# A change to a kernel

A Trainium2 kernel in raw Bass. Each change is traced through the code before it is run; then its result is given, and at the end why.

## The inputs

From the reference program:

~~~python
kernel_name = 'mk_adj_preln_d1_adj_r2_5e1ae0'
~~~

The reference program's inputs, by name, type and shape:

~~~text
x: float32 [32, 256, 512]
adj: float32 [32, 256, 256]
L0_gnn_n2e_q_w: float32 [512, 512]
L0_gnn_n2e_q_b: float32 [512]
L0_gnn_n2e_k_w: float32 [512, 512]
L0_gnn_n2e_k_b: float32 [512]
L0_gnn_n2e_v_w: float32 [512, 512]
L0_gnn_n2e_v_b: float32 [512]
L0_gnn_e2n_q_w: float32 [512, 512]
L0_gnn_e2n_q_b: float32 [512]
L0_gnn_e2n_k_w: float32 [512, 512]
L0_gnn_e2n_k_b: float32 [512]
L0_gnn_e2n_v_w: float32 [512, 512]
L0_gnn_e2n_v_b: float32 [512]
L0_gnn_norm1_g: float32 [512]
L0_gnn_norm1_b: float32 [512]
L0_gnn_norm2_g: float32 [512]
L0_gnn_norm2_b: float32 [512]
L0_gnn_norm3_g: float32 [512]
L0_gnn_norm3_b: float32 [512]
L0_gnn_ffn_w1: float32 [2048, 512]
L0_gnn_ffn_b1: float32 [2048]
L0_gnn_ffn_w2: float32 [512, 2048]
L0_gnn_ffn_b2: float32 [512]
~~~

## The kernel

This version passes the check below. Parts that the changes do not touch are left out, as marked.

~~~python
from contextlib import ExitStack
import concourse.bass as bass
from concourse import mybir
F32 = mybir.dt.float32
F32R = mybir.dt.float32r
BF16 = mybir.dt.bfloat16
ALU = mybir.AluOpType
ACT = mybir.ActivationFunctionType
AX_X = mybir.AxisListType.X
P = 128
B, N, D, H = 32, 256, 512, 8
HD = D // H
FF = 4 * D
DC = D // P
NT = N // P
PAIRS = H // 2
FT = FF // P
ROWS = 4 * P
RT = ROWS // P
PASSES = B * N // ROWS
SCALE = HD ** -0.5
LN_EPS = 1e-5
MASKED = -1e30
GROUPS = 8
BN_S, BN_A = 6, 2
BLOCK = 32
ROW_STEP = 4 * D
QUAD = 4
QUADS = H // QUAD
SIDE_PIECES = [
# ... lines 31 to 33 left out
SIDE_SPLITS = [([2], [3], [4]), ([5], [6, 7], [])]
END_PIECES = [([(2, 0), (2, 1), (3, 0)], [(3, 1)], []), ([], [(0, 0), (0, 1), (1, 0), (1, 1)], [])]
END_SPLITS = [([2], [3], []), ([], [0, 1], [])]
LAST_PIECES = [([(6, 1), (7, 0), (7, 1)], [], []), ([], [], [])]
LAST_SPLITS = [([6, 7], [], []), ([], [], [])]
BETWEEN_PIECES, BETWEEN_SPLITS = [(4, 0), (4, 1), (5, 0), (5, 1), (6, 0)], [4, 5]
TURNS = [(0, 0), (0, 1), (1, 0), (1, 1)]
SETUP_ORDER = [("w", 0), ("w", 1), ("g", 0), ("g", 1), ("w", 2), ("w", 3), ("g", 2), ("w", 4), ("g", 3), ("w", 5),
               ("g", 4), ("w", 6), ("g", 5), ("w", 7), ("g", 6), ("w", 8), ("g", 7), ("w", 9), ("w", 10), ("w", 11)]
COLUMN_VECTORS = ["n2e_q_b", "n2e_k_b", "e2n_q_b", "e2n_k_b", "norm1_g", "norm1_b"]
WEIGHTS = ["n2e_q_w", "n2e_k_w", "n2e_v_w", "e2n_q_w", "e2n_k_w", "e2n_v_w"]
def hold(engine, passed):
    engine.sem_inc(passed, 1)
class FeedWeights:
    PARTS = 8
    HALVES = 2 * PARTS
    SIZE = FF
    ORDER = [0, 2, 4, 6, 8, 9, 10, 1, 3, 11, 5, 7, 12, 13, 14, 15]
    FIRST = 4
    AT_QUADS_EDGES = {0: (0,), 1: (1, 2)}
    AT_QUADS_END = {1: (3,)}
    def __init__(self, nc, ctx, w1, w2):
        self.region = ctx.enter_context(nc.sbuf_tensor("matrices", [P, 2 * self.PARTS * self.SIZE], F32R))
        self.w1_dram, self.w2_dram = w1, w2
        self.staged = [ctx.enter_context(nc.semaphore(f"feed_staged{i}")) for i in range(4)]
        self.hi_ready = ctx.enter_context(nc.semaphore("feed_hi_ready"))
        self.lo_ready = ctx.enter_context(nc.semaphore("feed_lo_ready"))
    def place(self, i):
        if i < self.FIRST:
            return (1, 1) if i == 1 else (0, max(i, 1))
        return 2 + i % 2, (i - self.FIRST) // 2 + 1
    def count(self, m):
        return self.ORDER.index(m) + 1
    def words(self, start, count):
        return self.region[:, start:start + count]
    def half(self, m, lo):
        return self.words((2 * (m // 2) + lo) * self.SIZE + (m % 2) * (self.SIZE // 2), self.SIZE // 2)
    def source(self, m):
        n = m // 2
        if n < DC:
            return self.w1_dram[n * P:(n + 1) * P, (m % 2) * FF // 2:(m % 2 + 1) * FF // 2]\
                .rearrange("p (t d) -> p t d", t=2)
        first = (n - DC) * 4 * P + (m % 2) * 2 * P
        return self.w2_dram[first:first + 2 * P, :].rearrange("(f p) d -> p f d", p=P)
    def w1(self, lo, d, f):
        return self.words((2 * d + lo) * self.SIZE + f * P, P)
    def w2(self, lo, f):
        return self.words((2 * (DC + f // 4) + lo) * self.SIZE + (f % 4) * D, D)
def slot_of(att, batch):
    if att == 1 and isinstance(batch, int) and batch == 0:
        return 2
    if att == 2 and isinstance(batch, int) and batch == B - 1:
        return 1
    return att
class Half:
    def __init__(self, att, batch, par, pos, before=None, side=None, ahead=True, turn=None):
        self.att, self.batch, self.par, self.pos = att, batch, par, pos
        self.before, self.side, self.ahead, self.turn = before, side, ahead, turn
        self.head0 = pos * H
# ... lines 93 to 101 left out
class Side:
    def __init__(self, att, batch, par):
        self.att, self.batch, self.par = att, batch, par
        self.slot = slot_of(att, batch)
        if att == 1:
            self.index = max(2 * batch - 1, 0)
        else:
            self.index = 2 * B - 1 if batch == B - 1 else 2 * batch + 2
        self.first = (GROUPS - 2) * self.index - 2
        self.by_pe = self.index < 4 or self.index == 2 * B - 1
        self.turned = 2 * min(self.index, 4) if self.by_pe else 2 * (self.index - 4)
        self.late = self.index == 2 * B - 1
    def projection(self, j):
        if self.att == 1:
            return "qk"[j % 2], 2 * ((j - 2) // 2)
        return "qk"[j // 4], 2 * (j % 2)
def first_half(k, par, before=True, side=True, ahead=True):
    return Half(1, k, par, 2 * k - 1,
                before=Half(2, k - 2, par, 2 * k - 2) if before else None,
                side=Side(2, k - 1, 1 - par) if side else None, ahead=ahead,
                turn=Side(1, k + 1, 1 - par) if k + 1 < B else None)
def second_half(k, par, side=True, ahead=True):
    return Half(2, k, par, 2 * k + 2,
                before=Half(1, k + 1, 1 - par, 2 * k + 1),
                side=Side(1, k + 2, par) if side else None, ahead=ahead,
                turn=Side(2, k + 1, 1 - par) if k + 2 < B else None)
def last_half(end):
    return Half(2, B - 1, 1, 2 * B - 1, before=end, ahead=False)
def at_least(engine, semaphore, value):
    if isinstance(value, int) and value <= 0:
        return
    engine.wait_ge(semaphore, value)
class Rows:
    def __init__(self, nc, ctx):
        def sb(name, shape, dt=F32):
            return ctx.enter_context(nc.sbuf_tensor(name, shape, dt))
        def sem(name):
            return ctx.enter_context(nc.semaphore(name))
# ... lines 140 to 160 left out
        self.heads_part, self.heads_t = sb("heads_part", [P, N]), [sb(f"heads_t{i}", [P, N]) for i in range(2)]
        self.ident = sb("ident", [P, P])
        self.neg_half = sb("neg_half", [P, NT])
        self.inv_sums = sb("inv_sums", [P, NT, H])
# ... lines 165 to 168 left out
        self.heads_ps = [ctx.enter_context(nc.psum_tensor(f"heads_ps{i}", [P, 512], F32)) for i in range(2)]
# ... lines 170 to 188 left out
    def heads_across(self, act, h, p):
        pair = h.pos * PAIRS + p
        act.wait_ge(self.s_pv, h.head0 + 2 * p + 2)
        at_least(act, self.s_heads_t, pair)
        for a in range(2):
            own, other = slice(a * HD, (a + 1) * HD), slice((1 - a) * HD, (2 - a) * HD)
            last = act.activation(self.heads_part[own, :], self.heads_ps[p % 2][other, a * N:(a + 1) * N], ACT.Copy)
        last.then_inc(self.s_heads_part, 1)
    def heads_sum(self, dve, h, p):
        pair = h.pos * PAIRS + p
        dve.wait_ge(self.s_heads_part, pair + 1)
        at_least(dve, self.s_rows_ps, pair - 1)
        for a in range(2):
            own = slice(a * HD, (a + 1) * HD)
            last = dve.tensor_tensor(self.heads_t[p % 2][own, :], self.heads_ps[p % 2][own, a * N:(a + 1) * N],
                                     self.heads_part[own, :], ALU.add)
        last.then_inc(self.s_heads_t, 1)
    def transpose_heads(self, pe_eng, h, p):
        pair = h.pos * PAIRS + p
        pe_eng.wait_ge(self.s_heads_t, pair + 1)
        for t in range(NT):
            s = slice(t * P, (t + 1) * P)
            last = pe_eng.transpose(self.heads_ps[p % 2][:, s], self.heads_t[p % 2][:, s], self.ident[:, :])
        last.then_inc(self.s_rows_ps, 1)
    def head_rows(self, dve, h, p):
        pair = h.pos * PAIRS + p
        dve.wait_ge(self.s_inv, h.pos * QUADS + p // 2 + 1)
        dve.wait_ge(self.s_rows_ps, pair + 1)
        dve.tensor_tensor(self.rows[h.slot][:, p, :].rearrange("p (t a d) -> p t a d", t=NT, a=2),
                          self.heads_ps[p % 2][:, 0:NT * P].rearrange("p (t a d) -> p t a d", t=NT, a=2),
                          self.inv_sums[:, :, 2 * p:2 * p + 2].unsqueeze(3).to_broadcast([P, NT, 2, HD]), ALU.mult)\
            .then_inc(self.s_rows, 1)
    def residual(self, pool, h, src):
        pool.wait_ge(self.s_rows, (h.pos + 1) * PAIRS)
        for t in range(NT):
            r = self.rows[h.slot][:, :, t * P:(t + 1) * P]
            pool.wait_ge(self.s_biased, NT * h.pos + t + 1)
            add = pool.tensor_tensor(r, r, src[:, t, :].rearrange("p (c n) -> p c n", c=PAIRS), ALU.add)
        add.then_inc(self.s_res, 1)
    def row_moments(self, dve, h):
        dve.wait_ge(self.s_res, h.pos + 1)
        for t in range(NT):
            dve.bn_stats(self.row_stats[:, t, :], self.rows[h.slot][:, :, t * P:(t + 1) * P]).then_inc(self.s_row_stats, 1)
        for t in range(NT):
            dve.wait_ge(self.s_row_stats, h.pos * 2 * NT + t + 1)
            hold(dve, self.s_passed["dve"])
            dve.bn_aggr(self.row_mv[:, t, :], self.row_stats[:, t, :]).then_inc(self.s_row_stats, 1)
        dve.wait_ge(self.s_row_stats, (h.pos + 1) * 2 * NT)
        dve.tensor_scalar(self.row_var[:, :], self.row_mv[:, :, 1], LN_EPS, None, ALU.add).then_inc(self.s_row_var, 1)
    def row_power(self, pool, h):
        pool.wait_ge(self.s_row_var, h.pos + 1)
        pool.tensor_tensor(self.row_rstd[:, :], self.row_var[:, :], self.neg_half[:, :], ALU.pow)\
            .then_inc(self.s_row_rstd, 1)
    def normalise(self, pool, h):
        pool.wait_ge(self.s_row_rstd, h.pos + 1)
        for t in range(NT):
            r = self.rows[h.slot][:, :, t * P:(t + 1) * P]
            last = pool.tensor_scalar(r, r, self.row_mv[:, t, 0:1], self.row_rstd[:, t:t + 1], ALU.subtract, ALU.mult)
        last.then_inc(self.s_ln, 1)
    def z_turn(self, dve, r, c):
        if c == 0:
            dve.wait_ge(self.s_z_blocks, (r + 1) * 16 * (P // BLOCK))
        dve.transpose(self.z_t[:, c, :], self.z_blocks[:, c, :]).then_inc(self.s_z_turned, 1)
    def z_raw(self, act, r, c):
        act.wait_ge(self.s_z_turned, r * DC + c + 1)
        act.activation(self.z_t[:, c, :], self.z_t[:, c, :], ACT.Identity, bias=self.bias2_c[:, c:c + 1],
                       scale=self.gain2_c[:, c:c + 1]).then_inc(self.s_z_raw, 1)
    def z_split(self, engine, r, c):
        engine.wait_ge(self.s_z_raw, r * DC + c + 1)
        engine.tensor_copy(self.z_t_hi[:, c, :], self.z_t[:, c, :]).then_inc(self.s_z_hi, 1)
        engine.wait_ge(self.s_z_hi, r * DC + c + 1)
        engine.tensor_tensor(self.z_t_lo[:, c, :], self.z_t[:, c, :], self.z_t_hi[:, c, :].bitcast(F32), ALU.subtract)\
            .then_inc(self.s_z_lo, 1)
    def store_node(self, sp, half, node_rows):
        sp.wait_ge(self.s_ln, half.pos + 1)
        hold(sp, self.s_passed["sp"])
        for t in range(NT):
            sp.dma_start(node_rows[bass.ds(half.batch * N + t * P, P), :].rearrange("p (c n) -> p c n", c=PAIRS),
                         self.rows[half.slot][:, :, t * P:(t + 1) * P]).then_inc(self.s_node, 16)
        sp.wait_ge(self.s_node, (half.batch + 1) * 16 * NT)
        hold(sp, self.s_passed["sp"])
def attention_part(nc, x, adj, adj_t, w, columns, bv1_row, bv2_row, peeled_rows, node_rows, ff_columns, feed, late):
    with ExitStack() as ctx:
        def sb(name, shape, dt=F32):
            return ctx.enter_context(nc.sbuf_tensor(name, shape, dt))
        def ps(name):
            return ctx.enter_context(nc.psum_tensor(name, [P, 512], F32))
        def sem(name):
            return ctx.enter_context(nc.semaphore(name))
        taken = [0]
        def place(chunks, width):
            start = taken[0]
            taken[0] += chunks * width
            return feed.words(start, chunks * width).rearrange("p (c n) -> p c n", c=chunks)
# ... lines 283 to 299 left out
        shared = (nc.sbuf_base + 31) // 32 * 32
        probs = sb("probs", [P, QUAD, NT, N])
        assert nc.sbuf_base == shared + 4 * QUAD * NT * N
        probs_t_hi = sb("probs_t_hi", [P, QUAD, NT, N], F32R)
        probs_t_lo = nc.alloc_sbuf_tensor_at("probs_t_lo", [P, QUAD, NT, N], F32R, offset=shared)
        late.rows[2] = sb("rows2", [P, PAIRS, NT * P])
        rows, heads_ps, inv_sums, ident, neg_half = late.rows, late.heads_ps, late.inv_sums, late.ident, late.neg_half
        bv_row = {a: sb(f"bv{a}_row", [P, D]) for a in (1, 2)}
        col = {n: sb(f"{n}_col", [P, DC]) for n in COLUMN_VECTORS}
        neg_max = sb("neg_max", [P, QUAD, NT])
        sums = {a: sb(f"sums{a}", [P, NT, H]) for a in (1, 2)}
        x_stats, x_mv = sb("x_stats", [P, NT, BN_S]), sb("x_mv", [P, NT, BN_A])
        x_var, x_rstd, x_shift = (sb(n, [P, NT]) for n in ("x_var", "x_rstd", "x_shift"))
        bias_parts = sb("bias_parts", [P, 2 * DC])
        quad_ps = [ps(f"quad_ps{i}") for i in range(QUAD)]
        proj_ps = [ps(f"proj_ps{i}") for i in range(2)]
        feed_stage = [pe[0][:, :, :].rearrange("p t d -> p (t d)"), blocks[:, :, :].rearrange("p c n -> p (c n)")]
        s_columns = sem("columns_loaded")
        s_bv = sem("value_biases_loaded")
        s_stage = [sem(f"weights_staged{i}") for i in range(2)]
        s_w_hi = sem("weights_hi")
        s_w_lo = sem("weights_lo")
        s_w_scaled = sem("weights_scaled")
        s_w_bias = sem("weight_bias_products")
        s_b_bcast = sem("bias_broadcast")
        s_consts = sem("constants_ready")
        s_biases = sem("biases_ready")
        s_x = sem("x_loaded")
        s_x_stats = sem("x_stats_ready")
        s_x_var = sem("x_var_ready")
        s_x_rstd = sem("x_rstd_ready")
        s_x_shift = sem("x_shift_ready")
        s_pe = sem("pe_ready")
        s_pe_stored = sem("pe_stored")
        s_pe_again = sem("pe_again_loaded")
        s_adj = sem("adj_loaded")
        s_mask = sem("mask_ready")
        s_turn_ps = sem("turned_by_pe")
        s_t_hi, s_t_lo = sem("turned_by_pe_hi"), sem("turned_by_pe_lo")
        s_edge_stored = sem("edge_stored")
        s_blocks = sem("blocks_loaded")
        s_turned = sem("blocks_turned")
        s_b_hi, s_b_lo = sem("turned_blocks_hi"), sem("turned_blocks_lo")
        s_group = sem("proj_group_done")
        s_hi = sem("proj_hi_ready")
        s_lo = sem("proj_lo_ready")
        s_scores = sem("scores_done")
        s_max = sem("max_ready")
        s_exp = sem("exp_ready")
        s_probs_t = sem("probs_transposed")
        s_pt_hi = sem("probs_t_hi_ready")
        s_pt_lo = sem("probs_t_lo_ready")
        s_pv, s_rows, s_inv, s_biased = late.s_pv, late.s_rows, late.s_inv, late.s_biased
        s_res, s_ln = late.s_res, late.s_ln
        s_ff_columns = sem("ff_columns_loaded")
        s_passed = {e: sem(f"passed_{e}") for e in ("sp", "pool", "dve")}
        edge_rows = nc.dram_tensor("edge_rows", [N, D], F32).ap()
        HALVES = 2 * len(WEIGHTS)
        CH = DC // 2
        stage = [rows[a][:, :, :].rearrange("p (c a) n -> p c (a n)", c=CH) for a in (1, 2)]
        def v_parts(slot, t, lo):
            quarters = v_both[slot][:, t, :, :].rearrange("p h n -> p (h n)").rearrange("p (c x d) -> p c x d", x=4, d=HD)
            return quarters[:, :, 1:3, :] if lo else quarters[:, :, 0::3, :]
        def mask_number(att, batch):
            if att == 1:
                return 0 if isinstance(batch, int) and batch == 0 else 2 * batch - 1
            if isinstance(batch, int) and batch == B - 1:
                return 2 * B - 1
            return 2 * batch + 2
        def schedule(do_setup, do_project, do_half, do_drain):
            do_setup()
            start = Half(1, 0, 0, 0, side=Side(1, 1, 1), ahead=False)
            do_half(start)
            do_half(Half(1, 1, 1, 1, before=start, ahead=False))
            do_project(Side(2, 0, 0))
            for k in range(B - 2):
                do_half(second_half(k, k % 2, ahead=k + 3 < B))
                do_half(first_half(k + 2, k % 2, ahead=k + 3 < B))
            end = second_half(B - 2, 0, side=False, ahead=False)
            end.side = Side(2, B - 1, 1)
            do_half(end)
            do_project(end.side)
            last = last_half(end)
            last.side = end.side
            do_half(last)
            do_drain(last)
        block = ctx.enter_context(nc.Block())
        @block.sync
        def _(sp):
            def load_x(batch, par):
                hold(sp, s_passed["sp"])
                sp.dma_start(pe[par][:, :, :], x[bass.ds(batch * N, N), :].rearrange(
                    "(t p) d -> p t d", p=P)).then_inc(s_x, 16)
            def load_adj(att, batch):
                src = adj_t if att == 1 else adj
                hold(sp, s_passed["sp"])
                sp.dma_start(adj_raw[:, :, :], src[bass.ds(batch * N, N), :].rearrange(
                    "(t p) n -> p t n", p=P)).then_inc(s_adj, 16)
            def store_pe(batch, par):
                sp.wait_ge(s_pe, batch + 1)
                hold(sp, s_passed["sp"])
                sp.dma_start(peeled_rows[bass.ds(batch * N, N), :].rearrange(
                    "(t p) d -> p t d", p=P), pe[par][:, :, :]).then_inc(s_pe_stored, 16)
# ... lines 403 to 416 left out
            def store_edge(half):
                sp.wait_ge(s_ln, half.pos + 1)
                hold(sp, s_passed["sp"])
                for t in range(NT):
                    sp.dma_start(edge_rows[t * P:(t + 1) * P, :].rearrange("p (c n) -> p c n", c=PAIRS),
                                 rows[half.slot][:, :, t * P:(t + 1) * P]).then_inc(s_edge_stored, 16)
            def load_feed(*halves):
                for i in halves:
                    at = feed.place(i)[0]
                    if i >= 2:
                        sp.wait_ge(feed.lo_ready, max(i - 1, 1) + (i == 3))
                        hold(sp, s_passed["sp"])
                    sp.dma_start(feed_stage[at].rearrange("p (t d) -> p t d", t=2), feed.source(feed.ORDER[i]))\
                        .then_inc(feed.staged[at], 16)
# ... lines 431 to 454 left out
            def project(side):
                if side.batch == 0:
                    store_pe(2, 0)
            def half(h):
                if h.att == 2:
# ... lines 460 to 471 left out
                    if h.ahead:
                        sp.wait_ge(s_res, h.before.pos + 1)
                        hold(sp, s_passed["sp"])
                        sp.wait_ge(s_pe_stored, (h.batch + 2) * 16)
# ... lines 476 to 514 left out
            def load_z_blocks():
                sp.wait_ge(feed.lo_ready, 2)
                hold(sp, s_passed["sp"])
                sp.wait_ge(s_mask, 2 * B)
                hold(sp, s_passed["sp"])
                for b in range(P // BLOCK):
                    sp.dma_start(
                        late.z_blocks[b * BLOCK:(b + 1) * BLOCK, :, :].rearrange("j c (a i) -> j c a i", i=BLOCK),
                        node_rows[0:ROWS, :].rearrange("(a j) (c n) -> j c a n", j=BLOCK, c=DC)
                        [:, :, :, b * BLOCK:(b + 1) * BLOCK]).then_inc(late.s_z_blocks, 16)
            def drain(h):
                sp.wait_ge(s_ff_columns, 48)
            schedule(setup, project, half, drain)
        @block.gpsimd
        def _(pool):
            def build_mask(att, batch, head0):
                number = mask_number(att, batch)
                pool.wait_ge(s_adj, (number + 1) * 16)
                at_least(pool, s_max, head0)
                hold(pool, s_passed["pool"])
                pool.tensor_scalar(mask[slot_of(att, batch)][:, :, :], adj_raw[:, :, :], 0.0, MASKED, ALU.is_le, ALU.mult)\
                    .then_inc(s_mask, 1)
            def setup():
                pool.memset(ident[:, :], 0.0).then_inc(s_consts, 1)
                pool.wait_ge(s_consts, 1)
                pool.affine_select(out=ident[:, :], in_=ident[:, :], compare_op=ALU.not_equal, fill=1.0,
                                   base=0, pattern=[[-1, P]], channel_multiplier=1).then_inc(s_consts, 1)
                pool.memset(neg_half[:, :], -0.5).then_inc(s_consts, 1)
                pool.wait_ge(s_consts, 3)
                x_power(0)
                build_mask(1, 0, 0)
                x_power(1)
            def x_power(batch):
                pool.wait_ge(s_x_var, batch + 1)
                pool.tensor_tensor(x_rstd[:, :], x_var[:, :], neg_half[:, :], ALU.pow).then_inc(s_x_rstd, 1)
            def bias_ahead(h):
                if h.att == 2:
                    pool.wait_ge(s_pe_again, (h.batch + 1) * 16)
                else:
                    pool.wait_ge(s_pe_stored, max(h.batch + 1, 2) * 16)
                    pool.wait_ge(s_max, h.head0 + 1)
                src = pe_again if h.att == 2 else pe[h.par]
                for t in range(NT):
                    pool.tensor_tensor(src[:, t, :], src[:, t, :], bv_row[h.att][:, :], ALU.add).then_inc(s_biased, 1)
            def split_turned(side):
                hi, lo = (pe_t_hi[side.par], pe_t_lo[side.par]) if side.att == 1 else (edge_t_hi, edge_t_lo)
                if side.att == 1:
                    pool.wait_ge(s_group, Side(2, side.batch - 2, side.par).first + 4)
                else:
                    pool.wait_ge(s_group, Side(2, side.batch - 1, side.par).first + GROUPS)
                for j in range(2):
                    raw = blocks[:, 0:2, :] if j else turned[:, :, :]
                    s = (slice(None), slice(2 * j, 2 * j + 2), slice(None))
                    pool.wait_ge(s_turned, side.turned + j + 1)
                    pool.tensor_copy(hi[s], raw).then_inc(s_b_hi, 1)
                    pool.wait_ge(s_b_hi, side.turned + j + 1)
                    pool.tensor_tensor(lo[s], raw, hi[s].bitcast(F32), ALU.subtract).then_inc(s_b_lo, 1)
            def project(side):
                if side.batch == 0:
                    x_power(2)
            def half(h):
                if h.is_first:
                    build_mask(1, 1, 0)
                elif h.is_second:
                    build_mask(2, 0, h.head0)
                elif h.is_before_last:
                    build_mask(2, B - 1, H * (2 * B - 2))
                elif h.side is not None and not h.is_last:
                    if h.att == 2:
                        build_mask(1, h.batch + 2, h.head0)
                    else:
                        build_mask(2, h.batch - 1, h.head0)
                if h.before is not None:
                    late.residual(pool, h.before, pe_again if h.before.att == 2 else pe[h.before.par])
# ... lines 589 to 600 left out
            def drain(h):
                pass
            schedule(setup, project, half, drain)
        @block.tensor
        def _(pe_eng):
            mm, tr = pe_eng.matmul, pe_eng.transpose
            def three(out, stat_hi, stat_lo, mov_hi, mov_lo, first, last):
                mm(out, stat_hi, mov_hi, start=first, stop=False)
                mm(out, stat_hi, mov_lo, start=False, stop=False)
                return mm(out, stat_lo, mov_hi, start=False, stop=last)
            def side_piece(side, j, c):
                m, bank = side.first + j, proj_ps[j % 2]
                last = None
                if j < 2:
                    if c == 0:
                        at_least(pe_eng, s_hi, side.first + 1 + j + 2 * side.late)
                        at_least(pe_eng, s_lo, side.first + 1 + j + 2 * side.late)
                    if c == 0 and j == 0:
                        if side.att == 1:
                            pe_eng.wait_ge(s_pe, side.batch + 1)
                        else:
                            pe_eng.wait_ge(s_ln, max(2 * side.batch, 1))
                    chunk = 2 * j + c
                    for t in range(NT):
                        src = pe[side.par][:, t, chunk * P:(chunk + 1) * P] if side.att == 1 else \
                            rows[slot_of(1, side.batch)][:, chunk, t * P:(t + 1) * P]
                        last = tr(bank[:, c * N + t * P:c * N + (t + 1) * P], src, ident[:, :])
                    if c == 1:
                        last.then_inc(s_turn_ps, 1)
                    return
                if c == 0:
                    at_least(pe_eng, s_hi, m - 1)
                    at_least(pe_eng, s_lo, m - 1)
                    if side.by_pe and j in ((4, 5) if side.late else (2, 3)):
                        pe_eng.wait_ge(s_t_hi, side.turned + j % 2 + 1)
                        pe_eng.wait_ge(s_t_lo, side.turned + j % 2 + 1)
                if j < 6:
                    kind, pair0 = side.projection(j)
                    name = ("n2e_" if side.att == 1 else "e2n_") + kind + "_w"
                    edge = side.att == 2 and kind == "k"
                    hi, lo = (edge_t_hi, edge_t_lo) if edge else (pe_t_hi[side.par], pe_t_lo[side.par])
                    o = (pair0 + c) * P
                    for d in range(DC):
                        if c == 0 and d % 2 == 0 and j == (2 if side.att == 1 else 4) and not side.by_pe:
                            pe_eng.wait_ge(s_b_hi, side.turned + d // 2 + 1)
                            pe_eng.wait_ge(s_b_lo, side.turned + d // 2 + 1)
                        if side.by_pe and (j, c, d) == (4 if side.late else 2, 0, 2):
                            pe_eng.wait_ge(s_t_hi, side.turned + 2)
                            pe_eng.wait_ge(s_t_lo, side.turned + 2)
                        last = three(bank[:, c * N:(c + 1) * N], w_hi[name][:, d, o:o + P], w_lo[name][:, d, o:o + P],
                                     hi[:, d, :], lo[:, d, :], d == 0, d == DC - 1)
                else:
                    name = "n2e_v_w" if side.att == 1 else "e2n_v_w"
                    hi, lo = (edge_t_hi, edge_t_lo) if side.att == 2 else (pe_t_hi[side.par], pe_t_lo[side.par])
                    t = j - 6
                    for d in range(2 * c, 2 * c + 2):
                        last = three(bank[:, :], hi[:, d, t * P:(t + 1) * P], lo[:, d, t * P:(t + 1) * P],
                                     w_hi[name][:, d, :], w_lo[name][:, d, :], d == 0, d == DC - 1)
                if c == 1:
                    last.then_inc(s_group, 1)
            def scores(h, p):
                if p == 0:
                    first = Side(h.att, h.batch, h.par).first
                    pe_eng.wait_ge(s_hi, first + 6)
                    pe_eng.wait_ge(s_lo, first + 6)
                if p % 2 == 0:
                    at_least(pe_eng, s_pt_lo, h.head0 + 2 * p)
                for t in range(NT):
                    s = slice(t * P, (t + 1) * P)
                    for q, k in ((q_hi, k_hi), (q_hi, k_lo), (q_lo, k_hi)):
                        for a in range(2):
                            own, bank = slice(a * HD, (a + 1) * HD), quad_ps[2 * (p % 2) + a]
                            last = mm(bank[:, t * N:(t + 1) * N], q[h.slot][own, p, s], k[h.slot][own, p, :],
                                      start=q is q_hi and k is k_hi, stop=q is q_lo)
                last.then_inc(s_scores, 1)
            def transpose_probs(h, u):
                pe_eng.wait_ge(s_exp, h.head0 + u + 1)
                for j in range(NT):
                    for t in range(NT):
                        last = tr(quad_ps[u % QUAD][:, j * N + t * P:j * N + (t + 1) * P],
                                  probs[:, u % QUAD, t, j * P:(j + 1) * P], ident[:, :])
                last.then_inc(s_probs_t, 1)
            def weigh_values(h, p):
                if p == 0:
                    first = Side(h.att, h.batch, h.par).first
                    pe_eng.wait_ge(s_hi, first + GROUPS)
                    pe_eng.wait_ge(s_lo, first + GROUPS)
                at_least(pe_eng, s_rows, h.pos * PAIRS + p - 1)
                for a in range(2):
                    u = 2 * p + a
                    pe_eng.wait_ge(s_pt_hi, h.head0 + u + 1)
                    pe_eng.wait_ge(s_pt_lo, h.head0 + u + 1)
                    out = heads_ps[p % 2][:, a * N:(a + 1) * N]
                    for j in range(NT):
                        v = v_both[h.slot][:, j, u, :]
                        mm(out, v, probs_t_hi[:, u % QUAD, j, :], start=j == 0, stop=False)
                        last = mm(out, v, probs_t_lo[:, u % QUAD, j, :], start=False, stop=j == NT - 1)
                    last.then_inc(s_pv, 1)
            def bias_product(n):
                pe_eng.wait_ge(s_stage[n % 2], 16 * (n // 2 + 1))
                raw = stage[n % 2]
                if n < HALVES - 2:
                    pe_eng.wait_ge(s_columns, 16 * len(COLUMN_VECTORS))
                    for o in range(DC):
                        for c in range(CH):
                            d = CH * (n % 2) + c
                            last = mm(quad_ps[n % 2][:, o:o + 1], raw[:, c, o * P:(o + 1) * P],
                                      col["norm1_b"][:, d:d + 1], start=c == 0, stop=c == CH - 1)
                else:
                    pe_eng.wait_ge(s_b_bcast, 1)
                    for c in range(CH):
                        d = CH * (n % 2) + c
                        last = mm(heads_ps[0][:, :], probs[:, 0, :, :].rearrange("p t n -> p (t n)")[:, d * P:(d + 1) * P],
                                  raw[:, c, :], start=d == 0, stop=d == DC - 1)
                last.then_inc(s_w_bias, 1)
            def setup():
                pe_eng.wait_ge(s_consts, 2)
                side = Side(1, 0, 0)
                for what, n in SETUP_ORDER:
                    if what == "g":
                        if n in (2, 3, 6):
                            pe_eng.wait_ge(s_w_hi, {2: 2, 3: 4, 6: 6}[n])
                            pe_eng.wait_ge(s_w_lo, {2: 2, 3: 4, 6: 6}[n])
                        side_piece(side, n, 0)
                        side_piece(side, n, 1)
                    elif n >= HALVES - 4:
                        bias_product(n)
                pe_eng.wait_ge(s_w_hi, HALVES)
                pe_eng.wait_ge(s_w_lo, HALVES)
                pe_eng.wait_ge(s_biases, 2)
            def project(side):
                for j, c in BETWEEN_PIECES if side.late else [(j, c) for j in range(GROUPS) for c in range(2)]:
                    side_piece(side, j, c)
            def side_pieces(h, q, place):
                if h.side is not None:
                    for j, c in h.pieces[q][place]:
                        side_piece(h.side, j, c)
            def half(h):
                for q in range(QUADS):
                    scores(h, 2 * q)
                    scores(h, 2 * q + 1)
                    if q == 0 and h.own_turn:
                        for j, c in TURNS:
                            side_piece(h.side, j, c)
                    side_pieces(h, q, 0)
                    for u in range(q * QUAD, (q + 1) * QUAD):
                        transpose_probs(h, u)
                    if q or h.before is not None:
                        late.transpose_heads(pe_eng, h if q else h.before, (2 * q - 2) % PAIRS)
                        late.transpose_heads(pe_eng, h if q else h.before, (2 * q - 1) % PAIRS)
                    side_pieces(h, q, 1)
                    weigh_values(h, 2 * q)
                    side_pieces(h, q, 2)
                    weigh_values(h, 2 * q + 1)
            def drain(h):
                pass
            schedule(setup, project, half, drain)
        @block.scalar
        def _(act):
            def project_hi(side, j):
                m, bank = side.first + j, proj_ps[j % 2]
                if j < 2:
                    act.wait_ge(s_turn_ps, side.turned + j + 1)
                    dst = pe_t_hi[side.par] if side.att == 1 else edge_t_hi
                    act.activation(dst[:, 2 * j:2 * j + 2, :].rearrange("p c n -> p (c n)"), bank[:, :], ACT.Copy)\
                        .then_inc(s_t_hi, 1)
                    return
                act.wait_ge(s_group, m + 1)
                if j < 6:
                    kind, pair0 = side.projection(j)
                    for c in range(2):
                        src, ch = bank[:, c * N:(c + 1) * N], pair0 + c
                        dst = k_hi if kind == "k" else q_hi
                        name = ("n2e_" if side.att == 1 else "e2n_") + kind + "_b"
                        last = act.activation(dst[side.slot][:, ch, :], src, ACT.Identity, bias=col[name][:, ch:ch + 1])
                    last.then_inc(s_hi, 1)
                else:
                    t = j - 6
                    act.activation(v_parts(side.slot, t, 0), bank[:, :].rearrange("p (c a d) -> p c a d", c=PAIRS, a=2),
                                   ACT.Copy).then_inc(s_hi, 1)
            def exps(h, u):
                act.wait_ge(s_max, h.head0 + u + 1)
                at_least(act, s_pv, h.head0 + u - u % QUAD)
                for t in range(NT):
                    last = act.activation(probs[:, u % QUAD, t, :], quad_ps[u % QUAD][:, t * N:(t + 1) * N], ACT.Exp,
                                          bias=neg_max[:, u % QUAD, t:t + 1], scale=-1.0,
                                          accum_out=sums[h.slot][:, t, u:u + 1])
                last.then_inc(s_exp, 1)
            def probs_hi(h, u):
                act.wait_ge(s_probs_t, h.head0 + u + 1)
                at_least(act, s_pv, h.head0 + u - u % QUAD)
                act.activation(probs_t_hi[:, u % QUAD, :, :].rearrange("p t n -> p (t n)"), quad_ps[u % QUAD][:, :],
                               ACT.Copy).then_inc(s_pt_hi, 1)
            def x_relu(batch, par):
                act.wait_ge(s_x_shift, batch + 1)
                for t in range(NT):
                    last = act.activation(pe[par][:, t, :], pe[par][:, t, :], ACT.Relu,
                                          bias=x_shift[:, t:t + 1], scale=x_rstd[:, t:t + 1])
                last.then_inc(s_pe, 1)
            def weight_hi(n):
                name = WEIGHTS[n // 2]
                if n < HALVES - 4:
                    act.wait_ge(s_stage[n % 2], 16 * (n // 2 + 1))
                else:
                    act.wait_ge(s_w_scaled, n - (HALVES - 4) + 1)
                act.activation(w_hi[name][:, CH * (n % 2):CH * (n % 2) + CH, :], stage[n % 2], ACT.Copy)\
                    .then_inc(s_w_hi, 1)
            def setup():
                act.wait_ge(s_columns, 16 * len(COLUMN_VECTORS))
                for what, n in SETUP_ORDER:
                    if what == "w":
                        weight_hi(n)
                        if n == 0:
                            x_relu(0, 0)
                        elif n == 7:
                            x_relu(1, 1)
                    else:
                        project_hi(Side(1, 0, 0), n)
                act.wait_ge(s_biases, 2)
            def feed_hi(i):
                at, loads = feed.place(i)
                act.wait_ge(feed.staged[at], 16 * loads)
                act.activation(feed.half(feed.ORDER[i], 0), feed_stage[at], ACT.Copy).then_inc(feed.hi_ready, 1)
            def project(side):
                for j in BETWEEN_SPLITS if side.late else range(GROUPS):
                    project_hi(side, j)
                    if side.batch == 0 and j == 3:
                        x_relu(2, 0)
            def side_splits(h, q, place):
                if h.side is not None:
                    for j in h.splits[q][place]:
                        project_hi(h.side, j)
# ... lines 833 to 860 left out
            def drain(h):
                pass
            schedule(setup, project, half, drain)
        @block.vector
        def _(dve):
            def project_lo(side, j):
                m, bank = side.first + j, proj_ps[j % 2]
                if j < 2:
                    dve.wait_ge(s_t_hi, side.turned + j + 1)
                    hi, lo = (pe_t_hi[side.par], pe_t_lo[side.par]) if side.att == 1 else (edge_t_hi, edge_t_lo)
                    s = (slice(None), slice(2 * j, 2 * j + 2), slice(None))
                    dve.tensor_tensor(lo[s].rearrange("p c n -> p (c n)"), bank[:, :],
                                      hi[s].rearrange("p c n -> p (c n)").bitcast(F32), ALU.subtract).then_inc(s_t_lo, 1)
# ... lines 874 to 888 left out
            def maxima(h, u):
                if u == 0:
                    dve.wait_ge(s_mask, mask_number(h.att, h.batch) + 1)
                if u % 2 == 0:
                    dve.wait_ge(s_scores, h.pos * PAIRS + u // 2 + 1)
                for t in range(NT):
                    s = quad_ps[u % QUAD][:, t * N:(t + 1) * N]
                    last = dve.tensor_tensor_reduce(s, s, mask[h.slot][:, t, :], -SCALE, 3e38, ALU.add, ALU.min,
                                                    neg_max[:, u % QUAD, t:t + 1])
                last.then_inc(s_max, 1)
            def probs_lo(h, u):
                dve.wait_ge(s_pt_hi, h.head0 + u + 1)
                dve.tensor_tensor(probs_t_lo[:, u % QUAD, :, :].rearrange("p t n -> p (t n)"), quad_ps[u % QUAD][:, :],
                                  probs_t_hi[:, u % QUAD, :, :].rearrange("p t n -> p (t n)").bitcast(F32),
                                  ALU.subtract).then_inc(s_pt_lo, 1)
            def inverse_sums(h, q):
                dve.wait_ge(s_exp, h.head0 + (q + 1) * QUAD)
                own = slice(q * QUAD, (q + 1) * QUAD)
                dve.reciprocal(inv_sums[:, :, own], sums[h.slot][:, :, own]).then_inc(s_inv, 1)
            def x_moments(batch, par):
                dve.wait_ge(s_x, (batch + 1) * 16)
                for t in range(NT):
                    dve.bn_stats(x_stats[:, t, :], pe[par][:, t, :]).then_inc(s_x_stats, 1)
                for t in range(NT):
                    dve.wait_ge(s_x_stats, batch * 2 * NT + t + 1)
                    hold(dve, s_passed["dve"])
                    dve.bn_aggr(x_mv[:, t, :], x_stats[:, t, :]).then_inc(s_x_stats, 1)
                dve.wait_ge(s_x_stats, (batch + 1) * 2 * NT)
                dve.tensor_scalar(x_var[:, :], x_mv[:, :, 1], LN_EPS, None, ALU.add).then_inc(s_x_var, 1)
            def x_shifts(batch):
                dve.wait_ge(s_x_rstd, batch + 1)
                dve.scalar_tensor_tensor(x_shift[:, :], x_mv[:, :, 0], -1.0, x_rstd[:, :], ALU.mult, ALU.mult)\
                    .then_inc(s_x_shift, 1)
            def turn_blocks(side):
                dve.wait_ge(s_blocks, (side.turned // 2 + 1) * 16 * (P // BLOCK))
                for j in range(2):
                    out = blocks[:, 0:2, :] if j else turned[:, :, :]
                    if j:
                        dve.wait_ge(s_turned, side.turned + 1)
                    dve.transpose(out.rearrange("p c n -> p (c n)"),
                                  blocks[:, 2 * j:2 * j + 2, :].rearrange("p c n -> p (c n)")).then_inc(s_turned, 1)
            def weight_lo(n):
# ... lines 931 to 940 left out
                dve.wait_ge(s_w_hi, n + 1)
                s = (slice(None), slice(CH * (n % 2), CH * (n % 2) + CH), slice(None))
                dve.tensor_tensor(w_lo[name][s], stage[n % 2], w_hi[name][s].bitcast(F32), ALU.subtract)\
                    .then_inc(s_w_lo, 1)
            def setup():
# ... lines 946 to 948 left out
                for c in range(DC):
                    last = dve.tensor_copy(probs[:, 0, :, :].rearrange("p t n -> p (t n)")[:, c * P:(c + 1) * P],
                                           col["norm1_b"][:, c:c + 1].to_broadcast([P, P]))
                last.then_inc(s_b_bcast, 1)
                for what, n in SETUP_ORDER:
# ... lines 954 to 959 left out
                    else:
                        project_lo(Side(1, 0, 0), n)
                dve.tensor_copy(bias_parts[:, 0:DC], quad_ps[0][:, 0:DC]).then_inc(s_biases, 1)
                dve.wait_ge(s_biases, 1)
                dve.tensor_tensor(bias_parts[:, DC:2 * DC], quad_ps[1][:, 0:DC], bias_parts[:, 0:DC], ALU.add)\
                    .then_inc(s_b_bcast, 1)
                dve.wait_ge(s_b_bcast, 2)
# ... lines 967 to 972 left out
            def feed_lo(i):
                m, at = feed.ORDER[i], feed.place(i)[0]
                dve.wait_ge(feed.hi_ready, i + 1)
                dve.tensor_tensor(feed.half(m, 1), feed_stage[at], feed.half(m, 0).bitcast(F32), ALU.subtract)\
                    .then_inc(feed.lo_ready, 1)
            def project(side):
                for j in BETWEEN_SPLITS if side.late else range(GROUPS):
                    project_lo(side, j)
                    if side.late:
                        dve.wait_ge(feed.lo_ready, feed.FIRST)
                        for c in (0, 1) if j == BETWEEN_SPLITS[0] else (2, 3):
                            late.z_turn(dve, 0, c)
                    if side.batch == 0 and j == 1:
                        x_moments(2, 0)
                    if side.batch == 0 and j == 2:
                        x_shifts(2)
            def side_splits(h, q, place):
                if h.side is not None:
                    for j in h.splits[q][place]:
                        project_lo(h.side, j)
# ... lines 993 to 1029 left out
            def drain(h):
                inverse_sums(h, QUADS - 1)
            schedule(setup, project, half, drain)
def feed_forward_part(nc, x, node_rows, feed, late, row_vectors, out):
    with ExitStack() as ctx:
        def sb(name, shape, dt=F32):
            return ctx.enter_context(nc.sbuf_tensor(name, shape, dt))
        def ps(name):
            return ctx.enter_context(nc.psum_tensor(name, [P, 512], F32))
        def sem(name):
            return ctx.enter_context(nc.semaphore(name))
# ... lines 1041 to 1080 left out
        def schedule(do_setup, do_pass, loop):
            do_setup()
            do_pass(0, 0, 0)
            do_pass(1, 1, 0)
            with loop(1, PASSES // 2 - 1) as i:
                do_pass(2 * i, 0, i)
                do_pass(2 * i + 1, 1, i)
            do_pass(PASSES - 2, 0, PASSES // 2 - 1)
            do_pass(PASSES - 1, 1, PASSES // 2 - 1, last=True)
# ... lines 1090 to 1092 left out
            def load(dst, src, r, s):
                hold(sp, f_passed["sp"])
                sp.dma_start(dst[:, :, :], src[bass.ds(r * ROWS, ROWS), :].rearrange(
                    "(t p) d -> p t d", p=P)).then_inc(s, 16)
            def load_blocks(r):
                hold(sp, f_passed["sp"])
                for b in range(P // BLOCK):
                    sp.dma_start(
                        z_blocks[b * BLOCK:(b + 1) * BLOCK, :, :].rearrange("j c (a i) -> j c a i", i=BLOCK),
                        node_rows[bass.ds(r * ROWS, ROWS), :].rearrange("(a j) (c n) -> j c a n", j=BLOCK, c=DC)
                        [:, :, :, b * BLOCK:(b + 1) * BLOCK]).then_inc(f_blocks, 16)
            def load_feed(i):
                at = feed.place(i)[0]
                if i >= feed.FIRST + 2:
                    sp.wait_ge(feed.lo_ready, i - 1)
                    hold(sp, f_passed["sp"])
                sp.dma_start(feed_stage[at - 2], feed.source(feed.ORDER[i])).then_inc(feed.staged[at], 16)
            def setup():
                load_feed(feed.FIRST)
                load_feed(feed.FIRST + 1)
                load(z[0], node_rows, 0, f_z[0])
                load(xr[0], x, 0, f_x[0])
                for dst, src in zip((gain2, bias2, gain3, bias3, b2_row), row_vectors):
                    sp.dma_start(dst[:, :], src.to_broadcast([P, D])).then_inc(f_vec, 16)
# ... lines 1117 to 1146 left out
            def setup():
                pool.memset(neg_half2[:, :], -0.5).then_inc(f_const, 1)
                pool.wait_ge(f_vec, 16 * 5)
                pool.tensor_tensor(bias2[:, :], bias2[:, :], b2_row[:, :], ALU.add).then_inc(f_b2, 1)
                pool.wait_ge(f_b2, 1)
                pool.wait_ge(f_const, 1)
            def finish(r, par):
                for t in range(RT):
                    pool.wait_ge(f_norm, r * RT + t + 1)
                    pool.tensor_tensor(z[par][:, t, :], z[par][:, t, :], gain3[:, :], ALU.mult).then_inc(f_gain, 1)
                for t in range(RT):
                    pool.wait_ge(f_gain, r * RT + t + 1)
                    pool.tensor_tensor(xr[par][:, t, :], xr[par][:, t, :], z[par][:, t, :], ALU.add)\
                        .then_inc(f_final, 1)
            def power(r):
                pool.wait_ge(f_var, r + 1)
                pool.tensor_tensor(rstd[:, :], var[:, :], neg_half2[:, :], ALU.pow).then_inc(f_rstd, 1)
# ... lines 1164 to 1224 left out
            def setup():
                pe_eng.wait_ge(feed.hi_ready, feed.FIRST)
                pe_eng.wait_ge(feed.lo_ready, feed.FIRST)
            def do_pass(r, par, i, last=False):
                for f in range(FT):
                    hidden(r, f)
                    if isinstance(r, int) and r == 0 and f == 1:
                        late.transpose_heads(pe_eng, last_rows, PAIRS - 2)
                        late.transpose_heads(pe_eng, last_rows, PAIRS - 1)
                    if f:
                        outcome(r, f - 1)
                outcome(r, FT - 1)
# ... lines 1237 to 1239 left out
            def feed_hi(i):
                at, loads = feed.place(i)
                act.wait_ge(feed.staged[at], 16 * loads)
                act.activation(feed.half(feed.ORDER[i], 0), feed_stage[at - 2].rearrange("p t d -> p (t d)"), ACT.Copy)\
                    .then_inc(feed.hi_ready, 1)
            def setup():
                late.heads_across(act, last_rows, PAIRS - 1)
            def do_pass(r, par, i, last=False):
                for f in range(FT):
                    n = r * FT + f
                    act.wait_ge(f_hid_ps, n + 1)
                    if not (isinstance(r, int) and r == 0 and f < 2):
                        act.wait_ge(f_hid_lo, n - 1)
                    act.activation(hid[f % 2][:, :], hid_ps[f % 2][:, :], ACT.Gelu, bias=b1_c[:, f:f + 1])\
                        .then_inc(f_hid, 1)
                    if isinstance(r, int) and r == 0 and feed.FIRST + f < feed.HALVES:
                        feed_hi(feed.FIRST + f)
                    if not last and f >= FT - DC - 1 and f < FT - 1:
                        late.z_raw(act, r + 1, f - (FT - DC - 1))
# ... lines 1259 to 1261 left out
            def rows_split(r, c):
                if c == 0:
                    dve.wait_ge(f_hid_ps, r * FT)
                late.z_split(dve, r, c)
            def feed_lo(i):
                m, at = feed.ORDER[i], feed.place(i)[0]
                dve.wait_ge(feed.hi_ready, i + 1)
                dve.tensor_tensor(feed.half(m, 1), feed_stage[at - 2].rearrange("p t d -> p (t d)"),
                                  feed.half(m, 0).bitcast(F32), ALU.subtract).then_inc(feed.lo_ready, 1)
            def setup():
                late.heads_sum(dve, last_rows, PAIRS - 1)
# ... lines 1273 to 1286 left out
            def moments(r, par):
                for t in range(RT):
                    dve.wait_ge(f_sum, r * RT + t + 1)
                    dve.bn_stats(stats[:, t, :], z[par][:, t, :]).then_inc(f_stats, 1)
            def spread(r):
                for t in range(RT):
                    dve.wait_ge(f_stats, r * 2 * RT + t + 1)
                    hold(dve, f_passed["dve"])
                    dve.bn_aggr(mv[:, t, :], stats[:, t, :]).then_inc(f_stats, 1)
                dve.wait_ge(f_stats, (r + 1) * 2 * RT)
                dve.tensor_scalar(var[:, :], mv[:, :, 1], LN_EPS, None, ALU.add).then_inc(f_var, 1)
            def normalise(r, par):
                dve.wait_ge(f_rstd, r + 1)
                for t in range(RT):
                    dve.tensor_scalar(z[par][:, t, :], z[par][:, t, :], mv[:, t, 0:1], rstd[:, t:t + 1],
                                      ALU.subtract, ALU.mult).then_inc(f_norm, 1)
            def sums(r, par):
                for t in range(RT):
                    dve.wait_ge(f_out_ps, r * RT + t + 1)
                    dve.wait_ge(f_node, r * RT + t + 1)
                    dve.tensor_tensor(z[par][:, t, :], out_ps[t][:, :], z[par][:, t, :], ALU.add).then_inc(f_sum, 1)
# ... lines 1308 to 1335 left out
def build(nc, x, adj, adj_t, w, columns, bv1_row, bv2_row, peeled_rows, node_rows, w1, w2, gain2_col,
          bias2_col, b1_col, row_vectors, out):
    with ExitStack() as ctx:
        feed = FeedWeights(nc, ctx, w1, w2)
        late = Rows(nc, ctx)
        attention_part(nc, x, adj, adj_t, w, columns, bv1_row, bv2_row, peeled_rows, node_rows,
                       (gain2_col, bias2_col, b1_col), feed, late)
        feed_forward_part(nc, x, node_rows, feed, late, row_vectors, out)
def kernel(**inputs):
# ... lines 1345 to 1349 left out
    def given(name, a):
        a = np.ascontiguousarray(a)
        arrays[name] = a
        return nc.dram_tensor(name, a.shape, mybir.dt.from_np(a.dtype), kind="ExternalInput").ap()
    def vector(name):
        return np.asarray(inputs["L0_gnn_" + name])
    def column(name):
        return vector(name).reshape(-1, P).T
    def row(name):
        return given(name + "_row", vector(name).reshape(1, -1))
# ... lines 1360 to 1364 left out
    columns = {n: given(n + "_c", column(n)) for n in COLUMN_VECTORS}
# ... lines 1366 to 1370 left out
    pe_rows = nc.dram_tensor("pe_rows", [B * N, D], F32).ap()
    node_rows = nc.dram_tensor("node_rows", [B * N, D], F32).ap()
    out = nc.dram_tensor("out", [B * N, D], F32, kind="ExternalOutput").ap()
# ... lines 1374 to 1378 left out
~~~

## The check

Each version is built for the chip and then run in the instruction-level simulator with its race detector on. The run must end, and the outputs must be finite and agree with the reference within bounds. A version can fail by a data race, a semaphore race, a deadlock, NaN or inf, wrong values, a read of memory that it has not written, or a refusal by the build. The simulator fills memory that was never written with NaN and refuses most reads of bytes that still belong to an earlier tile.

## Change 1, to the kernel above

~~~diff
--- before.py
+++ after.py
@@ -673,13 +673,17 @@
                             last = mm(bank[:, t * N:(t + 1) * N], q[h.slot][own, p, s], k[h.slot][own, p, :],
                                       start=q is q_hi and k is k_hi, stop=q is q_lo)
                 last.then_inc(s_scores, 1)
-            def transpose_probs(h, u):
-                pe_eng.wait_ge(s_exp, h.head0 + u + 1)
-                for j in range(NT):
-                    for t in range(NT):
-                        last = tr(quad_ps[u % QUAD][:, j * N + t * P:j * N + (t + 1) * P],
-                                  probs[:, u % QUAD, t, j * P:(j + 1) * P], ident[:, :])
-                last.then_inc(s_probs_t, 1)
+            def transpose_probs(h, p):
+                pe_eng.wait_ge(s_exp, h.head0 + 2 * p + 2)
+                for own in range(2):
+                    for j in range(NT):
+                        for t in range(NT):
+                            for a in (0, 1) if own == 0 else (1, 0):
+                                u, half_rows = (2 * p + (a ^ own)) % QUAD, slice(a * HD, (a + 1) * HD)
+                                first = j * N + t * P + a * HD
+                                last = tr(quad_ps[u][:, first:first + HD], probs[half_rows, u, t, j * P:(j + 1) * P],
+                                          ident[half_rows, half_rows])
+                last.then_inc(s_probs_t, 2)
             def weigh_values(h, p):
                 if p == 0:
                     first = Side(h.att, h.batch, h.par).first
@@ -743,8 +747,8 @@
                         for j, c in TURNS:
                             side_piece(h.side, j, c)
                     side_pieces(h, q, 0)
-                    for u in range(q * QUAD, (q + 1) * QUAD):
-                        transpose_probs(h, u)
+                    transpose_probs(h, 2 * q)
+                    transpose_probs(h, 2 * q + 1)
                     if q or h.before is not None:
                         late.transpose_heads(pe_eng, h if q else h.before, (2 * q - 2) % PAIRS)
                         late.transpose_heads(pe_eng, h if q else h.before, (2 * q - 1) % PAIRS)
~~~

### Trace

1. Hunks, in order.
 - Hunk 1: `transpose_probs` takes a pair `p` in place of a head `u`. It waits once on `s_exp`, issues 64-row transposes from `probs[half_rows, ...]` with `ident[half_rows, half_rows]` into 64-column pieces of two `quad_ps` banks, and raises `s_probs_t` by 2 on the last.
 - Hunk 2: the four calls per quad become `transpose_probs(h, 2 * q)` and `transpose_probs(h, 2 * q + 1)`.

2. Which pieces are written? `NT` is 2 and `HD` is 64. Take p = 0. With `own` = 0 the order of `a` is 0, 1, so `a ^ own` gives bank 0 from rows 0-63, then bank 1 from rows 64-127, for each of four (j, t). With `own` = 1 the order is 1, 0: rows 64-127 go to bank 0 (1 ^ 1 = 0) and rows 0-63 to bank 1. Each bank gets both halves of all four blocks: 8 pieces of 64 columns fill 512. At p = 1 the banks are 2 and 3. At p = 2, `(4 + ...) % 4` returns to 0 and 1; the last, p = 3, gives 2 and 3. No block is missed.

3. Do the values land where the old ones did? The old call put `probs[:, u, t, j*P:(j+1)*P]` transposed at column `j*N + t*P`. Row r became column `j*N + t*P + r`. The new piece takes rows `a*64 + r'` and starts at `j*N + t*P + a*HD`, so row `a*64 + r'` has the same column. For j = 1, t = 1, a = 1 the start is 256 + 128 + 64 = 448, ending at 512. The layout agrees with what `probs_hi` and `probs_lo` read from the whole bank.

4. Are shapes and operands legal? Input is [64, 128], identity [64, 64], output [128, 64] fp32 in one bank. `ident[64:128, 64:128]` is a diagonal block of the identity made by `affine_select`, and the tensor queue passed `pe_eng.wait_ge(s_consts, 2)` in setup. Both operands start at partition 0 or both at 64, and the output at partition 0. Fp32 in and fp32 out match the former call. `scores` already uses 64-row operands at both starts with fp32 outputs across 128 partitions. Nothing printed makes these operands illegal.

5. Do two row tiles meet in one bank? The Trainium skill's page on PSUM says different row tiles cannot access the same bank at the same time, and that software must keep them apart. Call the row tiles r0, r1 and the banks b0, b1. While `own` = 0 the stream is (r0,b0), (r1,b1), repeated: neighbours that may overlap use different banks. While `own` = 1 it is (r1,b0), (r0,b1), repeated: again different banks.

6. The turn is the sharp spot: ..., (r0,b0), (r1,b1), then (r1,b0), (r0,b1). Can (r1,b0) overlap the earlier (r0,b0)? Between them stands (r1,b1), on the same 64 rows as (r1,b0), so those rows must finish streaming it first; (r0,b0) started before it and has the same 64 columns. Can (r0,b1) overlap (r1,b1)? The skill's TensorE page says matmuls start and end in program order, so (r0,b1) cannot start before (r1,b0), which stands behind (r1,b1) on its own rows. Had the second order also been 0, 1, (r0,b1) would directly follow (r1,b1) on a free row tile and collide. The clause `(0, 1) if own == 0 else (1, 0)` closes that. Some drain overlap in the array is not quantified by the skill, so a little doubt remains.

7. Neighbours on the tensor queue. Before the call are `scores` on `quad_ps` and side pieces on `proj_ps`. The `scores` writes to b0 and b1 ended before `maxima` and `exps`, which the `s_exp` wait covers. Pair p + 1 uses the other two banks. After it, `transpose_heads` writes `heads_ps` and side pieces write `proj_ps`. The next `scores` into these banks waits on `at_least(pe_eng, s_pt_lo, h.head0 + 2 * p)`.

8. Does another engine touch a bank being transposed? `exps(h, u)` reads `quad_ps[u % QUAD]` and writes `probs`. The first two transposes touch both banks, so both exps must be over. `s_exp` gains 1 per head, and the wait is `head0 + 2*p + 2`: 2 for p = 0, 8 for p = 3. The old wait for the second head was the same number. The bank is covered before the first write.

9. Are consumers released at the right time? `probs_hi` waits `h.head0 + u + 1`. After p = 0 the count is head0 + 2, meeting u = 0 and u = 1; after p = 1 it is head0 + 4. At u = 0 the wait for 1 is met by the jump to 2, when both banks are whole. Only this queue increments the semaphore, so no second increment can satisfy a wait early. The increment sits on the last transpose, and matmuls complete in program order, so earlier pieces on the other row tile are covered.

10. Is an increment of 2 allowed? The skill's overview gives compute semaphores an increment of 1. Printed compute increments are all 1, so none shows a 2. `then_inc` takes an amount, and the skill names no refusal for 2; a build check on it is the chief remaining doubt.

11. Can the later start deadlock? Head 2p's transpose now needs head 2p+1's exp. That exp needs `s_max` and `s_pv` at the quad's start, neither dependent on this quad's transposes. A cycle would need ScalarE or VectorE to issue `probs_hi(2p)` or `probs_lo(2p)` before `exps(2p+1)` or `maxima(2p+1)`. Those half bodies are left out, so their order is not shown. The printed tensor order issues both `scores` of the quad first, so nothing printed needs such interleaving.

12. Reuse of `probs`: the next quad's `exps` waits on `s_pv` for all heads of the previous quad. Those products follow the transposes on the tensor queue and need `s_pt_hi`, raised only after `s_probs_t`. The overwrite stays behind every read.

13. Weighing. Coverage, layout, waits and counts agree. The riskiest new access is the second row tile's write into a bank at the turn of `own`; the reversed order `(1, 0)` keeps a same-row-tile transpose in between and closes it. Lesser doubts are the increment of 2 and the unseen half bodies. The forecast is a pass.

Verdict before the run: it passes the check (chance of passing: 73 in 100).

### Result

The version failed with a data race.

~~~text
PsumBankConflict: PSUM bank conflict (core 0): PE WRITE(quad_ps0) and the earlier PE WRITE(quad_ps0) both use PSUM bank 2, partitions 0-31, and nothing orders them: the earlier instruction is PE instruction #223 and engine PE is only synchronized with PE instructions through #180. PSUM collision: two Tensor Engine matmuls from different row tiles (stationary operands at SBUF partitions 0 and 64, tiling mode 64x128) write the same PSUM bank quadrant (partitions 0-127 and 0-127) without ordering. The PE array runs different row tiles of one tiling mode concurrently; on trn2 this is NRT error 1004 (PSUM_COLLISION) at 4 or more fp32 columns per matmul and silently wrong sums at 1-2 columns.
Prior Instruction I-3678 :  PE Matmult out=[dt.float32@quad_ps0_set+384:[[512, 128], [1, 64]]] in=[dt.float32@ident_set:[[128, 64], [1, 64]], dt.float32@probs_set+384:[[2048, 64], [1, 128]]] start_tensor_calc=True stop_tensor_calc=True is_transpose=True tile_size=(64, 128) tile_position=(0, 0) 
Current Instruction I-3680 :  PE Matmult out=[dt.float32@quad_ps0_set+64:[[512, 128], [1, 64]]] in=[dt.float32@ident_set+8256:[[128, 64], [1, 64]], dt.float32@probs_set+131072:[[2048, 64], [1, 128]]] start_tensor_calc=True stop_tensor_calc=True is_transpose=True tile_size=(64, 128) tile_position=(64, 0) 
~~~

## Trying a fix

The prior write, I-3678, is `own` = 0, j = t = 1, a = 0: `first` = 256 + 128 = 384, tile_position (0, 0). The current one, I-3680, is `own` = 1, j = t = 0, a = 1: bank index 1 ^ 1 = 0, `first` = 64, tile_position (64, 0), row 64 of `probs` (64 * 2048 = 131072). Both write `quad_ps0`. I-3679 between them shares the later row tile but does not wait for row tile 0. The change's `for own in range(2)` switches row tiles with no wait, and `(1, 0)` only reorders the queue; bank 1 has the same turn. PE is synchronized only through #180; the prior write is #223. The repair must complete every `own` = 0 write before the first `own` = 1 write. One wait at the turn covers both banks; the `s_exp` wait precedes both halves.

~~~diff
--- before.py
+++ after.py
@@ -348,4 +348,5 @@
         s_exp = sem("exp_ready")
         s_probs_t = sem("probs_transposed")
+        s_probs_own = sem("probs_own_rows_transposed")
         s_pt_hi = sem("probs_t_hi_ready")
         s_pt_lo = sem("probs_t_lo_ready")
@@ -677,4 +678,7 @@
                 pe_eng.wait_ge(s_exp, h.head0 + 2 * p + 2)
                 for own in range(2):
+                    if own:
+                        last.then_inc(s_probs_own, 1)
+                        pe_eng.wait_ge(s_probs_own, h.pos * PAIRS + p + 1)
                     for j in range(NT):
                         for t in range(NT):
~~~

The last `own` = 0 transpose raises `s_probs_own` on completion, and PE waits before either bank changes row tile. Each half adds `PAIRS` increments and `pos` runs without gaps, so `h.pos * PAIRS + p + 1` is exact. Only PE raises the semaphore, before its own wait, so it cannot deadlock there. One more semaphore is used. The run stopped at #223, so the increment of 2 on `s_probs_t` and the unseen order of the exps could still hide a fault; both look sound. Chance of passing: 84 in 100.

The patched version passed the check.

The run confirms that one wait per pair at the turn cures the race and that `last.then_inc(s_probs_t, 2)` passes; the patched version was not run on a chip. It gives up overlap between the two passes. "must complete every" is too strong: I-3679 writes `quad_ps1`, so I-3680 need not wait for it. "stopped at #223" is false: #223 is the prior write. Calling the unseen exps order sound was a guess.

## Why change 1 failed

The deciding rule is in the Trainium skill's PSUM page and the message: different row tiles of one tiling mode may not write one bank × quadrant at once, and software must synchronise them. The passing kernel used full 128-row transposes, a single row tile.

A chip is likely harmed: the page measured error 1004 at 4 or more columns, and these writes have 64. This exact turn was not run on a chip.

The trace in hindsight. Step 6 reached the right pair and closed it wrongly: "those rows must finish streaming it first". It assumed that an intervening transpose on the second row tile, plus in-order start and end, amounts to ordering of the writes to bank 0. It closed the bank 1 pair, (r1,b1) and the later (r0,b1), by the same assumption. Finishing the stream is not finishing the PSUM write: the skill's TensorE page lets a matmul's roughly 128-cycle drain overlap the next fill, and these pieces stream 64 columns. Step 6 itself noted the drain overlap, wrongly said that the skill does not quantify it, and treated it as a little doubt.

Step 5 restated the demand that software keep the row tiles apart; no wait stands between the two `own` passes in the printed diff, which shows the fault before a run. Step 13 repeated the error. Step 10's chief doubt was misplaced: the patched version keeps `last.then_inc(s_probs_t, 2)`.

To carry over. When TensorE matmuls or transposes run in row tiles of one tiling mode, list every pair of writes to one PSUM bank × quadrant from different row tiles, neighbours or not, and require that a semaphore wait, direct or by way of another engine, or an explicit drain puts the later write after the earlier one's completion; reordering the issue so that another matmul stands between is not synchronisation.
